# A change to a kernel

A Trainium2 kernel in raw Bass. Each change is traced through the code before it is run; then its result is given, and at the end why.

## The inputs

From the reference program:

~~~python
kernel_name = 'mk_flamingo_gated_d2_seqx_r4_f7f04f'
~~~

The reference program's inputs, by name, type and shape:

~~~text
x: float32 [1, 2048, 256]
ctx_1024: float32 [1, 1601, 256]
mask_BxS2_bf1: bool [1, 1601]
g_xattn: float32 [2]
g_ffn: float32 [2]
L0_xattn_gm: float32 [256]
L0_xattn_bm: float32 [256]
L0_xattn_gl: float32 [256]
L0_xattn_bl: float32 [256]
L0_xattn_Wq: float32 [256, 1024]
L0_xattn_Wk: float32 [256, 1024]
L0_xattn_Wv: float32 [256, 1024]
L0_xattn_Wo: float32 [1024, 256]
L0_ffn_W1: float32 [1024, 256]
L0_ffn_b1: float32 [1024]
L0_ffn_W2: float32 [256, 1024]
L0_ffn_b2: float32 [256]
L0_ffn_scale: float32 []
L1_xattn_Wq: float32 [256, 256]
L1_xattn_bq: float32 [256]
L1_xattn_Wk: float32 [256, 256]
L1_xattn_bk: float32 [256]
L1_xattn_Wv: float32 [256, 256]
L1_xattn_bv: float32 [256]
L1_xattn_Wo: float32 [256, 256]
L1_xattn_bo: float32 [256]
L1_ffn_wqkv: float32 [2, 256, 1536]
L1_ffn_q_scale: float32 [2, 64]
L1_ffn_k_scale: float32 [2, 64]
L1_ffn_wo: float32 [2, 512, 256]
L1_ffn_ln_g: float32 [2, 256]
L1_ffn_ln_b: float32 [2, 256]
L1_ffn_w1: float32 [2, 256, 1364]
L1_ffn_b1: float32 [2, 1364]
L1_ffn_w2: float32 [2, 682, 256]
L1_ffn_b2: float32 [2, 256]
~~~

## The kernel

This version passes the check below. Parts that the changes do not touch are left out, as marked.

~~~python
import numpy as np
import concourse.bass as bass
from concourse import mybir
from contextlib import ExitStack
fp32 = mybir.dt.float32
fp16 = mybir.dt.float16
bf16 = mybir.dt.bfloat16
int32 = mybir.dt.int32
ALU = mybir.AluOpType
ACT = mybir.ActivationFunctionType
AX = mybir.AxisListType
P = 128
S, D = 2048, 256
CTX = 1601
ST = S // P
CT = -(-CTX // P)
# ... lines 17 to 19 left out
BANK = 512
# ... lines 21 to 23 left out
KEYS = KT * P
# ... lines 25 to 51 left out
class Memory:
# ... lines 53 to 59 left out
        self.PS = ctx.enter_context(nc.psum_tensor("PS", [P, 8, BANK], fp32))
    def sbuf(self, name, shape, dtype=fp32):
        return self.ctx.enter_context(self.nc.sbuf_tensor(name, shape, dtype))
    def sem(self, name):
        self.sems[name] = self.free.pop() if self.free else self.ctx.enter_context(self.nc.semaphore(name))
        return self.sems[name]
    def give_back(self, prefix, sp):
        ended = [self.sems.pop(name) for name in list(self.sems) if name.startswith(prefix)]
        for sem in ended:
# ... lines 69 to 164 left out
def score_maxima_dve(nc, m, dve, spans, partial, negated, at, row, scored, reduced, base_s, base_r):
    with dve.Fori(0, ST) as t:
        for s, (c0, n) in enumerate(spans):
            dve.wait_ge(scored, base_s + t * len(spans) + (s + 1))
# ... lines 169 to 177 left out
    dve.wait_ge(scored, base_s + (ST * len(spans) + 1))
    for a, r in zip(at, row):
        last = nc.vector.tensor_copy(r, m.PS[a:a + 1, 0:4, :].rearrange("p b c -> p (b c)"))
    last.then_inc(reduced, 1)
def context_attention(nc, m, x_d, ident_d, gates_d, ctx_d, mask_d, valid_d, aux_k_d, aux_q_d, affines_d, wq_d, wk_d, wv_d, wo_d):
    with ExitStack() as own:
# ... lines 184 to 193 left out
        probs = [sb(f"probs{i}", [P, 2 * BANK]) for i in range(4)]
# ... lines 195 to 217 left out
        NKU, NQU, NVU = -(-KEYS // BANK), S // BANK, -(-KT // 4)
        UNITS, NORMS = NKU + NQU + NVU, NKU + NQU
# ... lines 220 to 251 left out
        scored, exped, applied, summed = (m.sem(f"a_{n}") for n in ("scored", "exped", "applied", "summed"))
# ... lines 253 to 274 left out
        FIRST = [0, 1, 2, 12, 13, 14, 3, 4, 5, 6, 7, 8, 9, 10, 11, 15, 16, 17, 18, 19]
        def groups_for(u):
            if u < NKU:
                end = kcols[u][0] + kcols[u][1]
            elif u < NORMS:
                end = LAT0 + (u - NKU + 1) * BANK
            else:
                end = min(KEYS, (u - NORMS + 1) * BANK)
# ... lines 283 to 286 left out
        with nc.Block() as block:
            @block.sync
            def _(sp):
# ... lines 290 to 303 left out
                sp.dma_start(ctx_tile(CT - 1)[0:CLAST, :], ctx_d[(CT - 1) * P:CTX, :]).then_inc(ctx_in[3], 16)
# ... lines 305 to 320 left out
            def _(pool):
                nc.gpsimd.memset(ctx_tile(CT - 1), 0.0).then_inc(tail_cleared, 1)
# ... lines 323 to 348 left out
            def _(pe):
# ... lines 350 to 387 left out
                def score(i, n, e, guarded):
                    c, s = divmod(n, KT)
                    if n >= 2:
                        hold(exped, i * STEPS + (n - 1))
                    queries = slice(c * BANK, (c + 1) * BANK)
                    products = [(K_hi[e], Q_hi[e]), (K_lo[e], Q_hi[e]), (K_hi[e], Q_lo[e])]
                    if guarded:
                        products.append((aux_k, aux_q))
                    for j, (k, q) in enumerate(products):
# ... lines 397 to 401 left out
                    last.then_inc(scored, 1)
                def apply(i, n, e, first):
                    c, s = divmod(n, KT)
                    if s == 0 and not (first and c == 0):
                        hold(block_out, i * CHUNKS + c)
                    hold(exped, i * STEPS + (n + 1))
                    for h in range(2):
                        for g in range(2):
                            rows = slice(64 * g, 64 * g + 64)
                            last = nc.tensor.matmul(m.PS[64 * h:64 * h + 64, PVB + g, :], V[e][rows, s, 64 * h:64 * h + 64],
                                                    probs[n % 4][rows, h * BANK:(h + 1) * BANK],
                                                    start=(s == 0), stop=(s == KT - 1))
                    last.then_inc(applied, 1)
# ... lines 415 to 434 left out
                def maxima(i, e):
                    pe.wait_ge(max_cleared, i + 1)
                    for h in range(2):
                        rows = slice(64 * h, 64 * h + 64)
                        base = (i * 2 + h) * MAX_REDUCED
                        for t in range(ST):
                            queries = slice(t * P, (t + 1) * P)
                            for s, (c0, n) in enumerate(spans):
                                pe.wait_ge(max_reduced, base + (t * len(spans) + s))
                                for b in range(-(-n // BANK)):
                                    k0, w = c0 + b * BANK, min(BANK, n - b * BANK)
                                    for j, (q, k) in enumerate(((Q_hi[e], K_hi[e]), (Q_hi[e], K_lo[e]),
# ... lines 447 to 456 left out
                def steps(i, e, first, last_pair, guarded):
                    score(i, 0, e, guarded)
                    score(i, 1, e, guarded)
                    for n in range(STEPS):
                        if n + 2 < STEPS:
                            score(i, n + 2, e, guarded)
                        apply(i, n, e, first)
# ... lines 464 to 501 left out
                def pair(i, e, first, last_pair):
                    bits = pe.value_load(bound[0:1, 0:1].bitcast(int32))
                    pe.wait_ge(unit_free, (i + 1) * UNITS)
                    with pe.If(bits > SAFE_BITS):
                        maxima(i, e)
                        steps(i, e, first, last_pair, True)
                    with pe.Else():
                        nc.tensor.matmul(m.PS[0:1, 0, 0:1], peaks[:, 0:1], m.ident[:, 0:1], start=True,
                                         stop=True).then_inc(max_scored, 2 * MAX_SCORED)
                        steps(i, e, first, last_pair, False)
# ... lines 512 to 520 left out
                def first_units(units):
                    for u in units:
                        at = FIRST.index(u)
                        pe.wait_ge(ln_split, groups_for(u))
                        if at >= 4:
                            pe.wait_ge(unit_free, at - 3)
                        project(0, u, at % 4)
# ... lines 528 to 561 left out
                for u, bank in enumerate(LAST_MIX_BANKS):
# ... lines 563 to 568 left out
            def _(act):
# ... lines 570 to 583 left out
                def take_first(units):
                    for u in units:
                        take_unit(0, u, 0, FIRST.index(u) % 4, FIRST.index(u))
                        square(0, u, 0)
                def take_unit(i, u, e, bank, at=None):
                    act.wait_ge(projected, i * UNITS + ((u if at is None else at) + 1))
# ... lines 590 to 605 left out
                def take_half(i, c):
                    act.wait_ge(applied, i * STEPS + (c + 1) * KT)
                    act.wait_ge(block_out, i * CHUNKS + c)
                    nc.scalar.activation(half[:], m.PS[:, PVB, :], ACT.Copy).then_inc(halved, 1)
                def pair(i, e, first, last_pair):
                    for n in range(STEPS):
                        act.wait_ge(scored, i * STEPS + (n + 1))
                        if n >= 4 or not first:
                            act.wait_ge(applied, i * STEPS + (n - 3))
                            act.wait_ge(summed, i * STEPS + (n - 3))
                        b0 = 2 * (n % 2)
                        nc.scalar.activation(probs[n % 4][:], m.PS[:, b0:b0 + 2, :].rearrange("p b c -> p (b c)"),
                                             ACT.Exp).then_inc(exped, 1)
# ... lines 619 to 661 left out
            def _(dve):
                steps = [0]
                def chain(ins):
                    steps[0] += 1
                    ins.then_inc(ln_step, 1)
                    dve.wait_ge(ln_step, steps[0])
# ... lines 668 to 671 left out
                def variance(kind):
                    dve.wait_ge(stats_done, CT + (ST if kind else 0))
# ... lines 674 to 676 left out
                    nc.vector.tensor_tensor(w[:, 1, :], me, mo, ALU.subtract)
# ... lines 678 to 700 left out
                def stage(G):
# ... lines 702 to 705 left out
                    for j, t in enumerate(tiles):
                        x = m.X[:, t, :] if kind else ctx_tile(t)
                        last = nc.vector.tensor_scalar(staged[G % 2][:, j * D:(j + 1) * D], x, mean[:, t:t + 1], rstd[:, t:t + 1],
                                                       ALU.subtract, ALU.mult)
                    last.then_inc(ln_staged, 1)
                def take_first(units):
                    for u in units:
                        take_unit(0, u, 0, FIRST.index(u) % 4, FIRST.index(u))
                def split_group(G):
# ... lines 715 to 717 left out
                    for k in range(DK):
                        last = nc.vector.tensor_tensor(kv_lo[:, k, c0:c0 + n], turned_kv(G, k)[:, 0:n], kv_hi[:, k, c0:c0 + n],
                                                       ALU.subtract)
                    last.then_inc(ln_split, 1)
                def split_weight(i, j):
# ... lines 723 to 729 left out
                    nc.vector.scalar_tensor_tensor(out=w_lo[w][:], in0=wqkv[w][:], scalar=W_SCALE, in1=w_hi[w][:],
                                                   op0=ALU.mult, op1=ALU.subtract).then_inc(w_split, 1)
# ... lines 732 to 738 left out
                def take_unit(i, u, e, bank, at=None):
                    if u < NORMS:
                        dve.wait_ge(split_hi, i * NORMS + (u + 1))
                    else:
                        dve.wait_ge(projected, i * UNITS + ((u if at is None else at) + 1))
                    if u < NKU:
                        c0, n = kcols[u]
                        last = nc.vector.scalar_tensor_tensor(
                            out=K_lo[e][:, c0:c0 + n], in0=m.PS[:, bank, 0:n], scalar=1.0 / W_SCALE,
                            in1=K_hi[e][:, c0:c0 + n], op0=ALU.mult, op1=ALU.subtract)
                    elif u < NORMS:
                        c0 = (u - NKU) * BANK
                        last = nc.vector.scalar_tensor_tensor(
                            out=Q_lo[e][:, c0:c0 + BANK], in0=m.PS[:, bank, :], scalar=SCALE / W_SCALE,
                            in1=Q_hi[e][:, c0:c0 + BANK], op0=ALU.mult, op1=ALU.subtract)
# ... lines 754 to 814 left out
                def accumulate(i, n):
                    c, s = divmod(n, KT)
                    sums, new = prob_sums[c % 2][:], probs[n % 4][:]
                    dve.wait_ge(exped, i * STEPS + (n + 1))
# ... lines 819 to 822 left out
                    if s < CT:
# ... lines 824 to 827 left out
                def pair(i, e, first, last_pair):
                    bits = dve.value_load(bound[0:1, 0:1].bitcast(int32))
# ... lines 830 to 869 left out
                nc.vector.memset(valid[:, CT:KT], 1.0)
                nc.vector.memset(valid_w[:, CT:KT], 1.0 / W_SCALE)
# ... lines 872 to 894 left out
                nc.vector.tensor_copy(valid[:, 0:CT], valid_in[:])
                nc.vector.tensor_scalar(valid_w[:, 0:CT], valid_in[:], 1.0 / W_SCALE, None, ALU.mult)
# ... lines 897 to 932 left out
                for u, bank in enumerate(LAST_MIX_BANKS):
# ... lines 934 to 936 left out
def lora_ffn(nc, m, w1_d, b1_d, w2_d, b2_d, scale_d, prefetch):
    CH = S // BANK
    PAIRED = 8
    with ExitStack() as own:
# ... lines 941 to 962 left out
        with nc.Block() as block:
# ... lines 964 to 1071 left out
            def _(dve):
                steps = [0]
                def chain(ins):
                    steps[0] += 1
                    ins.then_inc(ln_step, 1)
                    dve.wait_ge(ln_step, steps[0])
                def statistics():
# ... lines 1079 to 1083 left out
                    nc.vector.tensor_tensor(work[:, 1, :], me, mo, ALU.subtract)
# ... lines 1085 to 1094 left out
                def stage(g):
                    if g >= 2:
                        dve.wait_ge(turned, g - 1)
                    for j in range(4):
                        t = g * 4 + j
                        last = nc.vector.tensor_scalar(staged[g % 2][:, j, :], m.X[:, t, :], m.mean[:, t:t + 1],
                                                       m.rstd[:, t:t + 1], ALU.subtract, ALU.mult)
# ... lines 1102 to 1135 left out
                def output(c):
                    for u in range(2):
                        dve.wait_ge(down, c * 2 + (u + 1))
                        if c:
                            dve.wait_ge(added, c * 2)
                        nc.vector.scalar_tensor_tensor(out=out_b[u][:], in0=m.PS[:, DOWN + u, :], scalar=1 / FF_SCALE,
                                                       in1=b2[:].rearrange("p t d -> p (t d)"), op0=ALU.mult,
                                                       op1=ALU.add).then_inc(biased, 1)
                    for u in range(2):
                        dve.wait_ge(biased, c * 2 + (u + 1))
                        x = m.X[:, c * 4 + 2 * u:c * 4 + 2 * u + 2, :].rearrange("p t d -> p (t d)")
                        nc.vector.scalar_tensor_tensor(out=x, in0=out_b[u][:], scalar=m.gate[:, 2:3], in1=x,
                                                       op0=ALU.mult, op1=ALU.add).then_inc(added, 1)
                statistics()
                nc.vector.tensor_scalar(first[:], m.X[:, 0, :], m.mean[:, 0:1], m.rstd[:, 0:1],
                                        ALU.subtract, ALU.mult).then_inc(first_done, 1)
# ... lines 1152 to 1172 left out
                for c in range(CH):
                    split_tiles(c, range(LEAD, HT))
                    if c == 0:
                        split_tokens(3)
                    if c + 1 < CH:
                        split_tiles(c + 1, range(LEAD))
# ... lines 1179 to 1184 stand in the diff
    SIGNALS = ("w_in", "qkv_scaled", "qkv_hi", "qkv_split")
    PIECES = [(k, slice(c * BANK, (c + 1) * BANK)) for c in range(3) for k in range(DK)]
    def __init__(self, nc, m, sources):
        self.nc, self.sources = nc, sources
        self.hi, self.lo = m.sbuf("qkv_hi", [P, DK, 3 * INNER], fp16), m.sbuf("qkv_lo", [P, DK, 3 * INNER], fp16)
# ... lines 1190 to 1192 left out
    def split(self, pool, raw, l):
# ... lines 1194 to 1198 left out
        for i, (k, cols) in enumerate(self.PIECES):
            pool.wait_ge(s["qkv_scaled"], l * n + i + 1)
            take_hi(nc.gpsimd, self.hi[:, k, cols], raw[:, k, cols]).then_inc(s["qkv_hi"], 1)
        for i, (k, cols) in enumerate(self.PIECES):
            pool.wait_ge(s["qkv_hi"], l * n + i + 1)
            take_lo(nc.gpsimd, self.lo[:, k, cols], raw[:, k, cols], self.hi[:, k, cols]).then_inc(s["qkv_split"], 1)
def add_projected(nc, m, name, src, w, bias, gate):
    with ExitStack() as own:
        sb = lambda n, s, d=fp32: own.enter_context(nc.sbuf_tensor(f"{name}_{n}", s, d))
        srcT = sb("srcT", [P, DK, S])
        biased_sum = [sb(f"sum{i}", [P, BANK]) for i in range(2)]
# ... lines 1210 to 1247 left out
class ContextInputs:
    def __init__(self, nc, m, own, sources):
        sb = lambda n, s: own.enter_context(nc.sbuf_tensor(f"c_{n}", s, fp32))
# ... lines 1251 to 1255 left out
    def load(self, sp):
        ctxT_d, wq_d, wk_d, wv_d, bqk_d, bv_d = self.sources
        sp.dma_start(self.cT[:].rearrange("p (k n) -> p k n", k=DK), ctxT_d).then_inc(self.loaded, 16)
        for i, w_d in enumerate((wq_d, wk_d, wv_d)):
# ... lines 1260 to 1262 left out
def narrow_attention(nc, m, ci, rows_d, wo_d, bo_d, q_parts, k_parts, pw):
    SCALE = CH_D ** -0.5
    with ExitStack() as own:
        sb = lambda n, s, d=fp32: own.enter_context(nc.sbuf_tensor(f"c_{n}", s, d))
# ... lines 1267 to 1269 left out
        with ExitStack() as inner:
            si = lambda n, s, d=fp32: inner.enter_context(nc.sbuf_tensor(f"c_{n}", s, d))
            V = si("V", [P, CT, CH_HEADS, 32])
            xT = si("xT", [P, DK, S])
            Kop = [si(f"Kop{i}", [P, CTX], fp16) for i in range(2)]
            Qop = [si(f"Qop{i}", [P, S], fp16) for i in range(2)]
# ... lines 1276 to 1289 left out
            with ExitStack() as proj:
                sp_ = lambda n, s, d=fp32: proj.enter_context(nc.sbuf_tensor(f"c_{n}", s, d))
# ... lines 1292 to 1300 left out
                projected, acted, squared, low_done = (m.sem(f"c_{n}") for n in ("projected", "acted", "squared", "low"))
                v_projected, v_taken = m.sem("c_v_projected"), m.sem("c_v_taken")
                normed, peaked, peaks_turned, topped = (
                    m.sem(f"c_{n}") for n in ("lengths", "peaked", "peaks_turned", "topped"))
                ones_set, v_cleared, wq_scaled, bq_scaled = (
                    m.sem(f"c_{n}") for n in ("ones_set", "v_cleared", "wq_scaled", "bq_scaled"))
                stats_done, ln_step, root_wanted, root_done = (
                    m.sem(f"c_{n}") for n in ("stats", "ln_step", "root_wanted", "root_done"))
                staged_done, x_turned, x_moved = (m.sem(f"c_{n}") for n in ("staged", "x_turned", "x_moved"))
# ... lines 1310 to 1312 left out
                NK, NU, NV = len(K_UNITS), len(units), -(-CT // 2)
                RING, TURN_BANK, LENGTHS_AT = 4, 4, 2
                with nc.Block() as block:
# ... lines 1316 to 1344 left out
                    def _(pe):
# ... lines 1346 to 1380 left out
                        def values(v):
# ... lines 1382 to 1386 left out
                            for t in range(2 * v, min(2 * v + 2, CT)):
                                rows = P if t < CT - 1 else CLAST
# ... lines 1389 to 1445 left out
                    def _(dve):
                        steps = [0]
                        def chain(ins):
                            steps[0] += 1
                            ins.then_inc(ln_step, 1)
                            dve.wait_ge(ln_step, steps[0])
                        def statistics():
# ... lines 1453 to 1457 left out
                            nc.vector.tensor_tensor(work[:, 1, :], me, mo, ALU.subtract)
# ... lines 1459 to 1467 left out
                        def low(us):
                            for u in us:
                                qk, j, c0, n = units[u]
                                dve.wait_ge(acted, u + 1)
                                nc.vector.scalar_tensor_tensor(
                                    out=lo[qk][:, j, c0:c0 + n], in0=m.PS[:, u % RING, 0:n], scalar=bqk[:, qk, j:j + 1],
                                    in1=hi[qk][:, j, c0:c0 + n], op0=ALU.add, op1=ALU.subtract).then_inc(low_done, 1)
                        def stage(g):
                            if g >= 2:
                                dve.wait_ge(x_turned, g - 1)
                            for j in range(4):
                                t = g * 4 + j
                                last = nc.vector.tensor_scalar(staged[g % 2][:, j, :], m.X[:, t, :], m.mean[:, t:t + 1],
                                                               m.rstd[:, t:t + 1], ALU.subtract, ALU.mult)
# ... lines 1482 to 1501 left out
                        for v in range(NV):
                            dve.wait_ge(v_projected, v + 1)
                            for t in range(2 * v, min(2 * v + 2, CT)):
                                rows = P if t < CT - 1 else CLAST
# ... lines 1506 to 1518 left out
            Vh = [si(f"Vh{i}", [P, CT, 32]) for i in range(2)]
            probs = [ci.cT[:, i * 2 * BANK:(i + 1) * 2 * BANK] for i in range(3)]
            probs.append(ci.w[:, 0:2].rearrange("p i k d -> p (i k d)"))
            outT = [si(f"outT{i}", [P, BANK]) for i in range(2)]
            inverse = [si(f"inverse{i}", [P, 4, 4]) for i in range(2)]
# ... lines 1524 to 1530 stand in the diff
            MAX_SCORED, MAX_REDUCED = ST * len(spans) + 1, ST * len(spans) + 2
            row_cleared, max_scored, max_reduced = (m.sem(f"c_{n}") for n in ("row_cleared", "max_scored", "max_reduced"))
            scored, exped, applied, copied = (m.sem(f"c_{n}") for n in ("scored", "exped", "applied", "copied"))
            turned, inverted, normed, values_in = (m.sem(f"c_{n}") for n in ("turned", "inverted", "normed", "values_in"))
            krows = lambda t: P if t % CT < CT - 1 else CLAST
            with nc.Block() as block:
                @block.sync
# ... lines 1538 to 1544 stand in the diff
                def _(pool):
                    pw.split(pool, qkv_raw, 0)
                @block.tensor
                def _(pe):
                    bits = pe.value_load(bound[0:1, 0:1].bitcast(int32))
# ... lines 1550 to 1562 left out
                                                        tile_position=(0, row))
                        last.then_inc(max_scored, 1)
                    def score(i, n, first=False):
                            t, hp = n // 2, n % 2
                            e, r, c0 = t // CT, krows(t), t % CT * P
# ... lines 1568 to 1574 stand in the diff
                                last = nc.tensor.matmul(m.PS[0:r, STEP_BANKS[n] + b, :], Kop[e][rows, c0:c0 + r],
                                                        Qop[e][rows, q0:q0 + BANK], start=True, stop=True)
# ... lines 1577 to 1597 stand in the diff
                            pe.wait_ge(copied, n + 1)
                            for j in range(4):
                                last = nc.tensor.transpose(m.PS[:, 4 + e, j * P:(j + 1) * P], outT[e][:, j * P:(j + 1) * P],
                                                           m.ident[:])
                            last.then_inc(turned, 1)
                        for t in range(TILES):
                            for n in range(2 * t + 3, min(2 * t + 5, 2 * TILES)):
# ... lines 1605 to 1614 stand in the diff
                        if not last_pair and guarded:
                            take_maxima(i + 1)
                            for n in range(3):
                                score(i + 1, n)
                        return turn
                    HEAD_PAIRS = CH_HEADS // 2
                    pe.wait_ge(rows_in, 128)
                    with pe.If(bits <= SAFE_BITS):
# ... lines 1623 to 1626 left out
                        turn(1, CH_HEADS - 1)
                    with pe.Else():
# ... lines 1629 to 1633 left out
                            pair(j + 1, guarded=True)
                        turn = pair(HEAD_PAIRS - 1, last_pair=True)
                        turn(1, CH_HEADS - 1)
                @block.scalar
                def _(act):
# ... lines 1639 to 1648 stand in the diff
                                                     "p b c -> p (b c)"), ACT.Exp).then_inc(exped, 1)
                @block.vector
                def _(dve):
                    bits = dve.value_load(bound[0:1, 0:1].bitcast(int32))
                    def pair(i, first=False):
                        def place_values(e):
                            if not first:
# ... lines 1656 to 1663 stand in the diff
                            nc.vector.reciprocal(inverse[e][:], out[:, :, :, CH_D]).then_inc(inverted, 1)
                            dve.wait_ge(inverted, n + 1)
                            dst = attended[:, :, ds(n * CH_D, CH_D)].rearrange("p (q j) d -> p j q d", q=4)
                            nc.vector.tensor_tensor(dst, out[:, :, :, 0:CH_D],
                                                    inverse[e][:].unsqueeze(3).to_broadcast([P, 4, 4, CH_D]),
# ... lines 1669 to 1675 stand in the diff
                            last.then_inc(row_cleared, 1)
                            for e in range(2):
                                score_maxima_dve(nc, m, dve, spans, partial, negated, MAX_ROWS,
                                                 [Qop[e][row:row + 1, :] for row in MAX_ROWS], max_scored, max_reduced,
# ... lines 1680 to 1693 stand in the diff
DEPTH = 2
V_RING, K_RING, Z_RING = 6, 4, 3
ROOTS_FIRST, NORM_STEPS, SQUARE_CLIP = 3, 5, (1e-12 * FF_SCALE) ** 2
RAW, W1_PARTS, W2_PARTS = 3, 6, 3
SPLIT_AT = range(2, 2 + W1_PARTS + W2_PARTS)
SCORE_BANK, QK_BANK, V_BANK, OUT_BANK = 3, 0, 2, 7
HEAD_AT = [4 * (p // 4) + 2 * (p % 2) + (p // 2) % 2 for p in range(LH)]
ATTENTION_SIGNALS = (
    "scored", "qk_projected", "v_projected", "turned", "spread", "in_turned", "mixed", "probs_turned", "applied",
    "exped", "spread_moved", "moved", "in_moved", "squared", "valued", "probs_moved",
# ... lines 1704 to 1731 left out
def windowed_attention(nc, m, name, Z, tn, pw, wm, w, l, s):
    base = l * ST
    with ExitStack() as own:
# ... lines 1735 to 1746 left out
        scores, probs = sb("scores", [P, LH, 2 * P]), sb("probs", [P, LH, 2 * P])
# ... lines 1748 to 1753 left out
        def after(engine, sem, count):
            if count > 0:
                engine.wait_ge(s[sem], count)
        with nc.Block() as block:
# ... lines 1758 to 1761 left out
            def _(pe):
                def score(w):
# ... lines 1764 to 1768 left out
                    for c in range(4):
                        for e in range(2):
                            rows = slice(64 * e, 64 * e + 64)
                            bank, at = SCORE_BANK + c // 2 * 2 + e, c % 2 * 2 * P
                            if last_slot < slot:
                                last = nc.tensor.matmul(m.PS[:, bank, at:at + 2 * P], qT[rows, c, :],
                                                        kT[rows, c, last_slot:slot + 1, :].rearrange("p o n -> p (o n)"),
                                                        start=True, stop=True)
                            else:
                                for j, sl in enumerate((last_slot, slot)):
                                    last = nc.tensor.matmul(m.PS[:, bank, at + j * P:at + (j + 1) * P], qT[rows, c, :],
                                                            kT[rows, c, sl, :], start=True, stop=True)
                        if c % 2:
                            last.then_inc(s["scored"], 1)
# ... lines 1783 to 1819 left out
                def turn_probs(w, g):
                    after(pe, "exped", 2 * (base + w) + g + 1)
                    if g == 0:
                        after(pe, "moved", base + min(w + 2, ST))
                    for p in range(4):
                        for kt in range(2):
                            at = (p % 2 * 2 + kt) * P
                            last = nc.tensor.transpose(m.PS[:, SCORE_BANK + 2 * g + p // 2, at:at + P],
                                                       probs[:, 4 * g + p, kt * P:(kt + 1) * P], m.ident[:])
                    last.then_inc(s["probs_turned"], 1)
                def apply(w, g):
                    after(pe, "valued", base + min(w + 4, ST))
                    after(pe, "added", base + w)
                    after(pe, "probs_moved", 2 * (base + w) + g + 1)
                    for c in (2 * g, 2 * g + 1):
                        for kt in range(2):
                            for e in range(2):
                                last = nc.tensor.matmul(m.PS[64 * e:64 * e + 64, V_BANK, c * P:(c + 1) * P],
                                                        V[:, (w - 1 + kt) % V_RING, 2 * c + e, :],
                                                        probsT[c // 2][:, c % 2 + 2 * e, kt, :], start=(kt == 0), stop=(kt == 1))
                    last.then_inc(s["applied"], 1)
# ... lines 1841 to 1859 left out
                for w in range(ST + 1):
# ... lines 1861 to 1879 left out
                    if inside(w):
# ... lines 1881 to 1883 left out
                        apply(w, 0)
                        apply(w, 1)
            @block.scalar
            def _(act):
                def expo(w, g):
# ... lines 1889 to 1891 left out
                    for p in range(4 * g, 4 * g + 4):
                        last = nc.scalar.activation(probs[:, p, :], scores[:, p, :], ACT.Exp, bias=minus_max[:, p:p + 1],
                                                    accum_out=sums[:, p:p + 1])
                    last.then_inc(s["exped"], 1)
# ... lines 1896 to 1986 left out
            def _(dve):
# ... lines 1988 to 2008 left out
                def invert(w):
                    after(dve, "exped", 2 * (base + w) + 2)
                    after(dve, "expanded", base + w)
                    nc.vector.reciprocal(inverse[:], sums[:]).then_inc(s["weighed"], 1)
                def normalize(w):
                    after(dve, "spread_moved", base + w + 1)
                    after(dve, "applied", 2 * (base + w) + 2)
# ... lines 2016 to 2018 left out
                def mask(w, g):
                    after(dve, "scored", 2 * (base + w) + g + 1)
                    after(dve, "exped", 2 * (base + w) + g - 1)
# ... lines 2022 to 2077 left out
                for w in range(ST + 1):
# ... lines 2079 to 2096 left out
                    if w in SPLIT_AT:
                        split_weights(SPLIT_AT.index(w))
# ... lines 2099 to 2107 left out
            def _(pool):
# ... lines 2109 to 2137 left out
                def root(w):
# ... lines 2139 to 2143 left out
                    steps = NORM_STEPS * (l * (ST - ROOTS_FIRST) + w - ROOTS_FIRST)
                    nc.gpsimd.tensor_scalar(limited, squared, SQUARE_CLIP, None, ALU.max).then_inc(s["norm_step"], 1)
                    pool.wait_ge(s["norm_step"], steps + 1)
                    nc.gpsimd.tensor_tensor(first, limited, minus_half[:], ALU.pow).then_inc(s["norm_step"], 1)
                    pool.wait_ge(s["norm_step"], steps + 2)
                    nc.gpsimd.tensor_tensor(product, limited, first, ALU.mult).then_inc(s["norm_step"], 1)
                    pool.wait_ge(s["norm_step"], steps + 3)
                    nc.gpsimd.tensor_tensor(step, product, first, ALU.mult).then_inc(s["norm_step"], 1)
                    pool.wait_ge(s["norm_step"], steps + 4)
                    nc.gpsimd.tensor_scalar(product, step, -0.5, 1.5, ALU.mult, ALU.add).then_inc(s["norm_step"], 1)
                    pool.wait_ge(s["norm_step"], steps + 5)
# ... lines 2155 to 2179 left out
class ShiftedNorm:
    SHIFT_BANKS, H_BANKS = (0, 1, 6, 6), (0, 6, 6, 6)
    def __init__(self, nc, m, sb, Z, shift, wm, s):
# ... lines 2183 to 2188 left out
        self.steps = 0
    def after(self, engine, sem, count):
        if count > 0:
            engine.wait_ge(self.s[sem], count)
# ... lines 2193 to 2234 left out
    def chain(self, dve, ins):
        self.steps += 1
        ins.then_inc(self.s["step"], 1)
        dve.wait_ge(self.s["step"], self.steps)
    def statistics(self, dve, l, c):
# ... lines 2240 to 2247 left out
        nc.vector.tensor_tensor(work[:, 1, :], me, mo, ALU.subtract)
# ... lines 2249 to 2256 left out
    def stage(self, dve, l, c):
# ... lines 2258 to 2260 left out
        for j in range(4):
            x = self.shifted[c % 2][:, j, :]
            last = nc.vector.tensor_scalar(x, x, self.mean[:, j:j + 1], self.rstd[:, j:j + 1], ALU.subtract, ALU.mult)
# ... lines 2264 to 2271 left out
def shifted_ffn(nc, m, name, Z, tn, pw, wm, tables, after_it, l, s, out_d=None):
    base = l * CH
    with ExitStack() as own:
# ... lines 2275 to 2288 left out
        def after(engine, sem, count):
            if count > 0:
                engine.wait_ge(s[sem], count)
        with nc.Block() as block:
# ... lines 2293 to 2372 left out
            def _(dve):
# ... lines 2374 to 2404 left out
                def output(c):
                    for u in range(2):
                        n = (base + c) * 2 + u
                        dve.wait_ge(s["down"], n + 1)
                        after(dve, "f_added", n - 1)
                        nc.vector.scalar_tensor_tensor(out=out_b[u][:], in0=m.PS[:, DOWN_BANK + u, :],
                                                       scalar=1 / FF_SCALE ** 2, in1=b2[:].rearrange("p t d -> p (t d)"),
                                                       op0=ALU.mult, op1=ALU.add).then_inc(s["biased"], 1)
                        dve.wait_ge(s["biased"], n + 1)
                        z = Z[:, 4 * c + 2 * u:4 * c + 2 * u + 2, :].rearrange("p t d -> p (t d)")
                        nc.vector.tensor_tensor(z, z, out_b[u][:], ALU.add).then_inc(s["f_added"], 1)
# ... lines 2416 to 2426 left out
                for c in range(CH):
# ... lines 2428 to 2439 left out
                    if after_it:
                        output(c)
# ... lines 2442 to 2444 left out
def local_transformer(nc, m, tables, layers, pw, out_d):
    s = {n: m.sem(f"d_{n}") for n in ATTENTION_SIGNALS + FFN_SIGNALS}
    with ExitStack() as own:
# ... lines 2448 to 2455 left out
        with nc.Block() as block:
            @block.vector
            def _(dve):
                for t in range(ST):
                    nc.vector.tensor_scalar(Z[:, t, :], m.X[:, t, :], m.mean[:, t:t + 1], m.rstd[:, t:t + 1],
                                            ALU.subtract, ALU.mult)
# ... lines 2462 to 2467 left out
        for l, w in enumerate(layers):
# ... lines 2469 to 2486 left out
def rotary_tables():
    f = np.float32
    half = np.arange(0, LD, 2, dtype=f)
    inv_freq = (f(1.0) / f(10000.0) ** (half / f(LD))).astype(f)
    pos = np.arange(S, dtype=f)
    angle = np.tile((pos[:, None] * inv_freq[None, :]).astype(f), 2)
    base = ((half + f(0.4 * LD)) / f(1.4 * LD)).astype(f)
    power = ((pos - S // 2) / f(P // 2)).astype(f)
    scale = np.tile((base[None, :] ** power[:, None]).astype(f), 2)
    cos, sin = np.cos(angle), np.sin(angle) * np.repeat(np.array([-1, 1], f), LD // 2)
    table = np.stack([np.stack([8 * cos * scale, cos / scale], 1), np.stack([8 * sin * scale, sin / scale], 1)])
# ... lines 2498 to 2555 left out
~~~

## The check

Each version is built for the chip and then run in the instruction-level simulator with its race detector on. The run must end, and the outputs must be finite and agree with the reference within bounds. A version can fail by a data race, a semaphore race, a deadlock, NaN or inf, wrong values, a read of memory that it has not written, or a refusal by the build. The simulator fills memory that was never written with NaN and refuses most reads of bytes that still belong to an earlier tile. The race detector takes semaphore waits and drains, with what follows from them, as order. Queue order serves between TensorE's matmuls and transposes, except in the row-tile case below; on another engine it does not order a compute instruction's write after an earlier compute instruction's read, whatever the distance. It also counts as data races, when nothing orders them, two engines on one PSUM bank and 32-partition quadrant, reads included; two matmuls from different row tiles of one tiling mode into one bank and quadrant; and two Pool instructions in which different Q7 cores both read or both write the same 16 partitions, the cores being counted from each operand's start partition. A wait on an engine's compute instruction covers its earlier compute instructions. Most reads of SBUF or PSUM bytes last written under another tensor's name are refused, padding included.

## Change 1, to the kernel above

~~~diff
--- before.py
+++ after.py
@@ -1179,6 +1179,8 @@
                     output(c)
 CH_HEADS, CH_D = 16, 16
 GROUP = 4
+EXP_LOG2E, EXP_MAGIC, EXP_LEAST = float(np.log2(np.e)), 12582912.0, -126.0
+EXP_TERMS = (1.00000007, 0.69314697, 0.2402212, 0.05550713, 0.00967554, 0.00132765)
 LH, LD = 8, 64
 INNER = LH * LD
 class ProjectionWeights:
@@ -1524,7 +1526,26 @@
             TILES = 2 * CT
             TURN_AT = 1
             STEP_BANKS = [(0, 2, 6)[n % 3] for n in range(2 * TILES - 1)] + [2]
-            EXPED_FOR = {0: -3, 1: 0, 2: -1, 2 * TILES - 1: 2 * TILES - 2}
+            BANK_FROM = {0: 2 * TILES - 4, 1: 2 * TILES - 1, 2: 2 * TILES - 2, 2 * TILES - 1: 2 * TILES - 3}
+            DVE_TILE, DVE_HALF = 3, (CT + 5, 0)
+            DVE_STEPS = (2 * DVE_TILE, 2 * DVE_TILE + 1, 2 * DVE_HALF[0] + DVE_HALF[1])
+            TILE_AT, HALF_AT, TURN_FIRST_AT = CT + 2, TILES - 1, CT + 4
+            N_DVE, N_ACT = len(DVE_STEPS), 2 * TILES - len(DVE_STEPS)
+            acted_to = lambda n: n - sum(d < n for d in DVE_STEPS)
+            EVENTS = []
+            for t in range(TILES):
+                if t != DVE_TILE:
+                    EVENTS.append((t, tuple(hp for hp in range(2) if (t, hp) != DVE_HALF)))
+                if t == TILE_AT:
+                    EVENTS.append((DVE_TILE, (0, 1)))
+                if t == HALF_AT:
+                    EVENTS.append((DVE_HALF[0], (DVE_HALF[1],)))
+            N_EVENTS = len(EVENTS)
+            event_of = lambda t, hp: next(i + 1 for i, (u, hps) in enumerate(EVENTS) if u == t and hp in hps)
+            HEAD_END = [max(event_of(t, hp) for t in range(e * CT, (e + 1) * CT) for hp in range(2)) for e in range(2)]
+            exp_in, exp_whole, dve_probs = (si(f"exp_{n}", [P, 4 * BANK]) for n in ("in", "whole", "probs"))
+            EXP_STEPS = 8
+            taken, dve_exped, exp_step = (m.sem(f"c_{n}") for n in ("taken", "dve_exped", "exp_step"))
             partial, negated = si("partial", [P, 1, 2, ST]), si("negated", [P, ST])
             qkv_raw = si("qkv_raw", [P, DK, 3 * INNER])
             spans = [(0, CTX)]
@@ -1538,7 +1559,7 @@
                 def _(sp):
                     pw.load(sp, qkv_raw, 0)
                     for h in range(2, CH_HEADS):
-                        sp.wait_ge(applied, (h - 1) * CT)
+                        sp.wait_ge(applied, (h // 2 - 1) * N_EVENTS + (event_of(CT - 1, 0) if h % 2 == 0 else N_EVENTS))
                         load_k(sp, h)
                         load_q(sp, h)
                 @block.gpsimd
@@ -1568,7 +1589,12 @@
                             if t % CT == 0 and hp == 0:
                                 pe.wait_ge(ops_in[e], (i + 1) * OPERANDS)
                             if n >= 3 or not first:
-                                pe.wait_ge(exped, i * (2 * TILES) + EXPED_FOR.get(n, n - 2))
+                                owner = BANK_FROM.get(n, n - 3)
+                                back = 1 if n < 3 else 0
+                                if owner in DVE_STEPS:
+                                    pe.wait_ge(taken, i * N_DVE + (DVE_STEPS.index(owner) + 1 - back * N_DVE))
+                                else:
+                                    pe.wait_ge(exped, i * N_ACT + (acted_to(owner) + 1 - back * N_ACT))
                             for b in range(2):
                                 q0 = (2 * hp + b) * BANK
                                 rows = slice(64 * b, 64 * b + 64)
@@ -1577,21 +1603,31 @@
                             last.then_inc(scored, 1)
                     def take_maxima(i):
                         pe.wait_ge(row_cleared, i + 1)
-                        pe.wait_ge(exped, i * (2 * TILES))
+                        pe.wait_ge(exped, i * N_ACT)
                         for e in range(2):
                             pe.wait_ge(ops_in[e], (i + 1) * OPERANDS)
                             maxima(e, (i * 2 + e) * MAX_REDUCED)
                         pe.wait_ge(max_reduced, (i + 1) * (2 * MAX_REDUCED))
                     def pair(i, first=False, last_pair=False, guarded=False):
-                        def apply(t):
+                        def apply(t, hps):
                             e, r = t // CT, krows(t)
                             if t % CT == 0:
                                 pe.wait_ge(values_in, i * 2 + (e + 1))
-                            pe.wait_ge(exped, i * (2 * TILES) + (2 * t + 2))
-                            for q in range(4):
-                                last = nc.tensor.matmul(m.PS[32 * q:32 * q + 32, 4 + e, :], Vh[e][0:r, t % CT, :],
-                                                        probs[2 * (t % 2) + q // 2][0:r, (q % 2) * BANK:(q % 2 + 1) * BANK],
-                                                        start=(t % CT == 0), stop=(t % CT == CT - 1),
+                            for hp in hps:
+                                if 2 * t + hp in DVE_STEPS:
+                                    pe.wait_ge(dve_exped, i * 2 + (1 if t == DVE_TILE else 2))
+                                else:
+                                    pe.wait_ge(exped, i * N_ACT + (acted_to(2 * t + hp) + 1))
+                            for q in range(2 * hps[0], 2 * hps[-1] + 2):
+                                if 2 * t + q // 2 in DVE_STEPS:
+                                    at = q if t == DVE_TILE else q % 2
+                                    p = dve_probs[0:r, at * BANK:(at + 1) * BANK]
+                                else:
+                                    p = probs[2 * (t % 2) + q // 2][0:r, (q % 2) * BANK:(q % 2 + 1) * BANK]
+                                last = nc.tensor.matmul(m.PS[32 * q:32 * q + 32, 4 + e, :], Vh[e][0:r, t % CT, :], p,
+                                                        start=(t % CT == 0),
+                                                        stop=(event_of(t, q // 2) == max(
+                                                            event_of(u, q // 2) for u in range(e * CT, (e + 1) * CT))),
                                                         tile_position=(0, 32 * q))
                             last.then_inc(applied, 1)
                         def turn(e, n):
@@ -1605,10 +1641,15 @@
                                 score(i, n)
                             if not last_pair and not guarded and t >= TILES - 2:
                                 score(i + 1, t - (TILES - 2))
-                            apply(t)
+                            if t != DVE_TILE:
+                                apply(t, tuple(hp for hp in range(2) if (t, hp) != DVE_HALF))
+                            if t == TILE_AT:
+                                apply(DVE_TILE, (0, 1))
+                            if t == HALF_AT:
+                                apply(DVE_HALF[0], (DVE_HALF[1],))
                             if t == TURN_AT and not first:
                                 turn(1, i * 2 - 1)
-                            if t == CT + 1:
+                            if t == TURN_FIRST_AT:
                                 turn(0, i * 2)
                         if not last_pair and not guarded:
                             score(i + 1, 2)
@@ -1639,10 +1680,16 @@
                     nc.scalar.preload_act_table(ACT.Exp)
                     for i in range(CH_HEADS // 2):
                         for n in range(2 * TILES):
+                            if n in DVE_STEPS:
+                                continue
                             t, hp = n // 2, n % 2
                             act.wait_ge(scored, i * (2 * TILES) + (n + 1))
-                            if i * TILES + t > 1:
-                                act.wait_ge(applied, i * TILES + t - 1)
+                            reader = t - 2
+                            if 2 * reader + hp in DVE_STEPS:
+                                reader -= 2
+                            if i * TILES + reader >= 0:
+                                back = 1 if reader < 0 else 0
+                                act.wait_ge(applied, (i - back) * N_EVENTS + event_of(reader + back * TILES, hp))
                             r = krows(t)
                             nc.scalar.activation(probs[2 * (t % 2) + hp][0:r, :],
                                                  m.PS[0:r, STEP_BANKS[n]:STEP_BANKS[n] + 2, :].rearrange(
@@ -1656,8 +1703,32 @@
                                 dve.wait_ge(normed, i * 2 + e - 1)
                             nc.vector.tensor_copy(Vh[e][:], V[:, :, ds(i * 2 + e, 1), :].rearrange("p t o c -> p (t o) c")
                                                   ).then_inc(values_in, 1)
-                        def output(e, n):
-                            dve.wait_ge(applied, n * CT + CT)
+                        def exponentials(steps, at):
+                            w = len(steps) * 2 * BANK
+                            x, whole, out = exp_in[:, 0:w], exp_whole[:, 0:w], dve_probs[:, 0:w]
+                            count = i * (2 * EXP_STEPS) + at * EXP_STEPS
+                            for k, n in enumerate(steps):
+                                dve.wait_ge(scored, i * (2 * TILES) + (n + 1))
+                                nc.vector.tensor_scalar(exp_in[:, k * 2 * BANK:(k + 1) * 2 * BANK],
+                                                        m.PS[:, STEP_BANKS[n]:STEP_BANKS[n] + 2, :].rearrange("p b c -> p (b c)"),
+                                                        EXP_LOG2E, EXP_LEAST, ALU.mult, ALU.max).then_inc(taken, 1)
+                            dve.wait_ge(taken, i * N_DVE + (DVE_STEPS.index(steps[-1]) + 1))
+                            nc.vector.tensor_scalar(whole, x, EXP_MAGIC, -EXP_MAGIC, ALU.add, ALU.add).then_inc(exp_step, 1)
+                            dve.wait_ge(exp_step, count + 1)
+                            nc.vector.tensor_tensor(x, x, whole, ALU.subtract).then_inc(exp_step, 1)
+                            dve.wait_ge(exp_step, count + 2)
+                            nc.vector.tensor_scalar(whole.bitcast(int32), whole, 127.0, float(2 ** 23), ALU.add,
+                                                    ALU.mult).then_inc(exp_step, 1)
+                            nc.vector.tensor_scalar(out, x, EXP_TERMS[5], None, ALU.mult).then_inc(exp_step, 1)
+                            for j, k in enumerate((4, 3, 2, 1)):
+                                dve.wait_ge(exp_step, count + (4 + j))
+                                nc.vector.scalar_tensor_tensor(out=out, in0=out, scalar=EXP_TERMS[k], in1=x, op0=ALU.add,
+                                                               op1=ALU.mult).then_inc(exp_step, 1)
+                            dve.wait_ge(exp_step, count + EXP_STEPS)
+                            nc.vector.scalar_tensor_tensor(out=out, in0=out, scalar=EXP_TERMS[0], in1=whole, op0=ALU.add,
+                                                           op1=ALU.mult).then_inc(dve_exped, 1)
+                        def output(e, n, end):
+                            dve.wait_ge(applied, end)
                             nc.vector.tensor_copy(outT[e][:], m.PS[:, 4 + e, :]).then_inc(copied, 1)
                             dve.wait_ge(turned, n + 1)
                             out = m.PS[:, 4 + e, :].rearrange("p (j q d) -> p j q d", q=4, d=32)
@@ -1669,7 +1740,7 @@
                                                     ALU.mult).then_inc(normed, 1)
                         with dve.If(bits > SAFE_BITS):
                             dve.wait_ge(rows_in, 128)
-                            dve.wait_ge(exped, i * (2 * TILES))
+                            dve.wait_ge(exped, i * N_ACT)
                             for e in range(2):
                                 for row in MAX_ROWS:
                                     last = nc.vector.memset(Qop[e][row:row + 1, :], 0.0)
@@ -1680,14 +1751,16 @@
                                                  (i * 2 + e) * MAX_SCORED, (i * 2 + e) * MAX_REDUCED)
                         place_values(0)
                         if not first:
-                            output(1, i * 2 - 1)
+                            output(1, i * 2 - 1, i * N_EVENTS)
                         place_values(1)
-                        output(0, i * 2)
+                        exponentials(DVE_STEPS[0:2], 0)
+                        output(0, i * 2, i * N_EVENTS + HEAD_END[0])
+                        exponentials(DVE_STEPS[2:3], 1)
                         return output
                     pair(0, first=True)
                     with dve.Fori(0, CH_HEADS // 2 - 1) as j:
                         output = pair(j + 1)
-                    output(1, CH_HEADS - 1)
+                    output(1, CH_HEADS - 1, CH_HEADS // 2 * N_EVENTS)
         add_projected(nc, m, "c_out", attended, wo, bo[:].rearrange("p t d -> p (t d)"), m.gate[:, 1:2])
 HID = 682
 GT = -(-HID // P)
~~~

### Trace

1. Hunks in order.
   - Constants `EXP_LOG2E`, `EXP_MAGIC`, `EXP_LEAST`, `EXP_TERMS`.
   - Schedule tables, three SBUF buffers of `[P, 2048]` fp32, and semaphores `taken`, `dve_exped`, `exp_step`.
   - Sync: thresholds on `applied` for the K/Q loads.
   - PE `score`: the bank-free wait goes to `exped` or `taken`.
   - PE `take_maxima` and `apply`: new counts, `hps`, `dve_probs` and stop flags.
   - PE tile loop: tile 3 and half (18,0) are deferred, and `turn(0)` moves.
   - ACT: skips three steps and has new waits.
   - DVE: adds `exponentials`, passes `end` to `output`, and waits on `exped` at `i * N_ACT`.

2. Numbers. CT=13, TILES=26, 52 steps. `DVE_STEPS`=(6,7,36), N_DVE=3, N_ACT=49. EVENTS: tiles 0,1,2 give 1..3; tiles 4..15 give 4..15; tile 3 gives 16; tiles 16..25 give 17..26, with tile 18 carrying only hp 1; the half (18,0) gives 27. So N_EVENTS=27 and HEAD_END=[16,27]. PE issues in the same order: `apply(15)` then `apply(DVE_TILE, (0, 1))`, and `apply(25)` then the half.

3. Are score banks freed correctly? Banks go 0,2,6 by n%3, with step 51 on bank 2. Owners: n=51 from 49; next pair n=0 from 48 (bank 0), n=1 from 51 (bank 2), n=2 from 50 (bank 6). `acted_to(48)`=45, so the wait is i*49-3, which is step 48 of pair i-1. n=1 gives i*49 and n=2 gives i*49-1. n=9 waits `taken` i*3+1, n=10 waits i*3+2, n=39 waits i*3+3. For n=8, owner 5 gives `exped` i*49+6, correct; for n=11, owner 8 has acted_to 6, so 7, correct. DVE reads of banks 0-3 start after `scored`, whose matmul itself waited for the earlier ACT reader. No two engines share a bank and quadrant here without such an order.

4. Does ACT overwrite `probs` too early? Tile t, half hp replaces tile t-2. At t=5 the reader is 3, a DVE tile, so it drops to 1: event 2, the slot's true last reader. At t=20, hp=0, 18 becomes 16: event 17. At t=20, hp=1 it stays 18: event 19. At t=0 in pair i: reader -2, (i-1)*27+event_of(24)=25. In pair 0 the guard `i * TILES + reader >= 0` skips only t=0,1, where no earlier reader exists. Tiles 3 and 18/hp0 never read `probs`, so the slots agree.

5. Can it deadlock? DVE per pair: place_values(0), output(1), place_values(1), exponentials(6,7), output(0), exponentials(36). PE issues score 6 at t=1, turn(1) at t=1 after the apply, score 7 at t=2, and first needs `taken` at t=3. Output(1) needs `applied` i*27 and turn(1), both before that. Output(0) needs event 16, issued at t=15; tile 3 there needs only exponentials(6,7). turn(0) is at t=17, score 36 was issued at t=16, and score 39 at t=18 waits `taken` 3, which DVE reaches after turn(0). The half at t=25 waits `dve_exped` i*2+2. ACT step 36 is skipped, and step 37 depends only on event_of(16,1)=17. At the end, `output(1, 15, 216)` matches 8*27. No cycle appears.

6. DVE chain, first call, pair 0: count=0. Two PSUM reads write `exp_in` halves; `taken`≥2; `whole` written (step 1); wait 1; `x = x - whole` (2); wait 2; the integer write (3) and `out = x*c5` (4). The integer write follows the subtract's read of `whole` through wait 2. Horner waits are 4,5,6,7, each covering the previous result, producing 8; wait 8; the final multiply reads `whole` and increments `dve_exped`. Eight increments match `EXP_STEPS`, and at=1 starts at i*16+8.

7. The final multiply has no wait on DVE behind it. Could the next call overwrite `exp_whole` or `dve_probs` while it runs? Between call A and call B stands `dve.wait_ge(applied, end)` with i*27+16; event 16 comes from the PE `apply(3)`, which waited `dve_exped` i*2+1. That orders both the final multiply and PE's reads before B. From B to the next pair's A stands output(1)'s wait at i*27, and event 27 waited `dve_exped` 2. `exp_in` is last read by Horner, covered by wait 8. Pair 0 has no predecessor. These edges are real semaphore edges, so the missing direct wait is harmless.

8. Bank accumulation. Bank 4 gets start at tile 0 and stop at tile 3 (event 16); bank 5 starts at t=13. Is a start clearing an open group? The Trainium skill's PSUM page says start clears bits in the written bank and quadrants only, and the other head is in another bank; each q owns its quadrant. For bank 5, q 0 and 1 stop at event 27, q 2 and 3 at event 26. `hps=(1,)` gives q=2,3; `(0,)` gives q=0,1 with `at = q % 2`, reading the 1024 columns call B wrote. Tile 3 uses at=q over 2048 columns: steps 6 and 7 in order. Both tiles have r=128, so full-partition PSUM reads touch written rows.

9. `Vh` and output banks. Tile 3 reads `Vh[0]` late; place_values(0) of the next pair waits `normed` i*2-1, i.e. output(0) of the last pair, after event 16. After `turn(1)`, bank 5 is next written by an `apply` at t=13, behind `values_in` i*2+2, placed after normed i*2. `turn(0)` into bank 4 waits `copied`, and that copy waited event 16.

10. Loads. Even h waits (h/2-1)*27+12: event 12 is tile 12, and score 25, the last on `Kop[0]`, was issued at t=11. Odd h waits the full 27. Order after PE reads holds. Guarded path: `exped` i*49 includes step 51, whose score follows all others; DVE steps were already taken before scores 9, 10 and 39.

11. Values. x = score*log2e, floored at -126; adding and subtracting 1.5*2^23 rounds to an integer in fp32; remainder within 0.5; the Horner loop yields c5x^5 through c1x, then +c0. (whole+127)*2^23 is at least 2^23 and exact in fp32, and converts to int32 below 2^31 while whole≤127. SAFE_BITS' value is left out; the guard subtracts maxima above it. The old ACT.Exp had no scale or bias, so the results match to about 1e-7. If the ALU kept more than fp32 between the two adds, this would fail, but the Trainium skill's VectorE page gives fp32 internal compute.

12. Legality and space. `tensor_scalar` from PSUM over two banks into SBUF fp32 is allowed; `scalar_tensor_tensor` has two SBUF inputs both starting at partition 0. Each buffer is written by its own name before it is read. Growth is 24 KiB per partition, placed after the projection scope has closed; the full total cannot be formed from the printed lines. Visible tensors (V 26.0, xT 16, X 16, attended about 16, qkv parts 24, cT 12.5, w 6, K/Q about 14.5 KiB and small ones) plus 24 come to about 165 KiB, under about 208.

13. Weighing. No fault was found. The riskiest new access is exponentials(36) overwriting `dve_probs` and `exp_whole`, closed by `dve.wait_ge(applied, end)` at event 16. Left over are SBUF space in unseen lines and the SAFE_BITS range. The forecast is a pass.

Verdict before the run: it passes the check (chance of passing: 86 in 100).

### Result

The version passed the check. It also gave the right result on a Trainium2 chip.

## Why change 1 passed

A near version deadlocked:

~~~text
DeadlockException: Deadlock detected!
simulate(): machine quiescent with 49 timeline(s) still parked — deadlock:
  core 0 I-67640: parked on SemWait { wait: SyncWait { sync_type: semaphore, id: 124, ant_name: Some("a_halved"), wait_mode: sem_ge_imm, wait_value: Some(27), wait_reg: None }, receive_overhead_ns: 0 }
  core 0 I-68063: parked on SemWait { wait: SyncWait { sync_type: semaphore, id: 132, ant_name: Some("a_topped"), wait_mode: sem_ge_imm, wait_value: Some(3), wait_reg: None }, receive_overhead_ns: 29 }
  core 0 I-72436: parked on SemWait { wait: SyncWait { sync_type: semaphore, id: 126, ant_name: Some("a_mixed"), wait_mode: sem_
~~~

From that version to this one:

~~~diff
--- before.py
+++ after.py
@@ -1528,7 +1528,7 @@
             STEP_BANKS = [(0, 2, 6)[n % 3] for n in range(2 * TILES - 1)] + [2]
             BANK_FROM = {0: 2 * TILES - 4, 1: 2 * TILES - 1, 2: 2 * TILES - 2, 2 * TILES - 1: 2 * TILES - 3}
-            DVE_TILE, DVE_HALF = 3, (CT + 4, 0)
+            DVE_TILE, DVE_HALF = 3, (CT + 5, 0)
             DVE_STEPS = (2 * DVE_TILE, 2 * DVE_TILE + 1, 2 * DVE_HALF[0] + DVE_HALF[1])
-            TILE_AT, HALF_AT, TURN_FIRST_AT = CT + 2, 2 * TILES // 2 - 2, CT + 4
+            TILE_AT, HALF_AT, TURN_FIRST_AT = CT + 2, TILES - 1, CT + 4
             N_DVE, N_ACT = len(DVE_STEPS), 2 * TILES - len(DVE_STEPS)
             acted_to = lambda n: n - sum(d < n for d in DVE_STEPS)
~~~

The tightest spot is the circle between PE and DVE around `turn(0, i * 2)`. DVE runs `output(0, ...)`, which waits on `turned`, before `exponentials(DVE_STEPS[2:3], 1)`. So PE must issue the turn at t = `TURN_FIRST_AT` = 17 before any score needs the third `taken`. With `DVE_HALF = (CT + 5, 0)` the step is 36. Its bank is reused by score 39, issued at t=18, after the turn.

The near version had `(CT + 4, 0)`, step 34. Its bank is reused by score 37, and `range(2 * t + 3, ...)` issues that at t=17, ahead of the turn in the same trip. PE waits for `taken` to reach 3, DVE waits in `output(0)` for `turned`, and neither moves. `HALF_AT` = 24 there plays no part in this circle.

The message names no pair. Its `a_` names are likely old names of recycled semaphores, since `Memory.sem` pops from `self.free`. On that reading, `a_topped` at 3 is likely PE's `taken` wait, and `a_halved` at 27 is likely sync's `applied` wait for h=3. The deciding rule, that an engine stopped at a wait issues nothing behind it, follows from the code's program order and the quiescence in the message.

The trace in hindsight. Step 5 decided it: score 39 at t=18 comes after turn(0) at t=17, which is exactly the margin the near version lost. Step 13 instead ranked the `dve_probs` overwrite as riskiest, though step 7 had closed it.

Step 5, "step 37 depends only on event_of(16,1)=17", is false: ACT also waits `scored` at i*52+38. Step 11, "the results match to about 1e-7", is false for the chip: the Trainium skill's ScalarE page measures exp off by up to 165 ULP, about 2e-5.

Step 12's total and step 11's `SAFE_BITS` range rested on left-out lines. The pass settles the space and the tested inputs; larger unguarded scores are not run.

To carry over. When part of a PSUM ring's draining moves to an engine that also waits on PE's later work, find the first score that reuses each moved step's bank and check that PE issues that awaited work before it.
